# A change to a kernel

A Trainium2 kernel in raw Bass. Each change is traced through the code before it is run; then its result is given, and at the end why.

## The inputs

From the reference program:

~~~python
kernel_name = 'mk_flamingo_gated_d1_seqx_r8_35eb1a'
~~~

The reference program's inputs, by name, type and shape:

~~~text
x: float32 [32, 128, 128]
ctx_1024: float32 [32, 128, 128]
g_xattn: float32 [1]
g_ffn: float32 [1]
L0_ffn_in_proj_w: float32 [384, 128]
L0_ffn_in_proj_b: float32 [384]
L0_ffn_out_proj_w: float32 [128, 128]
L0_ffn_out_proj_b: float32 [128]
L0_ffn_gate_w: float32 [8, 128]
L0_ffn_gate_b: float32 [8]
L0_ffn_expert_w: float32 [8, 128, 128]
L0_ffn_expert_b: float32 [8, 128]
L0_ffn_ln1_w: float32 [128]
L0_ffn_ln1_b: float32 [128]
L0_ffn_ln2_w: float32 [128]
L0_ffn_ln2_b: float32 [128]
~~~

## The kernel

This version passes the check below. Parts that the changes do not touch are left out, as marked.

~~~python
from contextlib import ExitStack
import numpy as np
import concourse.bass as bass
from concourse import mybir
ALU = mybir.AluOpType
ACT = mybir.ActivationFunctionType
AX_X = mybir.AxisListType.X
F32 = mybir.dt.float32
BF16 = mybir.dt.bfloat16
P = 128
B = 32
H = 16
D = P // H
HS = H // 2
NE = 8
HALF = NE // 2
G = 2
W = G * P
GROUPS = B // G
TILES = G * 4
HEADS = 4
RING = 4
PARTS = 3
SLOTS = 7
Q_PART = (0, 1, 0, 1, 0, 1, 2)
K_PART = (0, 1, 2, 0, 1, 2, 0)
STACK = SLOTS + 1
LAG = 13
AV_LAG = LAG + 2
U_COPY = AV_LAG + 4
U_TURN = U_COPY + 1
U_NORM = U_COPY + 2
U_ADD = U_COPY + 3
UNITS = 2 * GROUPS
SEQS = UNITS * G
LAST_TILE = UNITS * TILES
FIRST_SLOT = -3 * TILES
END_SLOT = LAST_TILE + AV_LAG + 8
AHEAD = 4
EARLY, LATER = 4, 28
LATE_STEP = 9
SCALE = float(D) ** -0.5
EPS = 1e-5
MASKED = -1e30
def gated_block_kernel(nc, x, ctx_in, g_x, g_f, wq_t, wk_t, wv_t, wo_t, bq, bk, bv, bo,
                       gate_t, gate_b, exp_t, exp_b, ln1w, ln1b, ln2w, ln2b,
                       cos_t, sin_t, ident, identb, mask_qk, mask_kq, out):
    es = ExitStack()
    with es:
        def sb(name, shape, dt=F32):
            return es.enter_context(nc.sbuf_tensor(name, shape, dt))
        def sem(name):
            return es.enter_context(nc.semaphore(name))
        idf = sb("idf", [P, P])
        idb = sb("idb", [P, P], BF16)
        esel = sb("esel", [P, 2, P], BF16)
        mqk = sb("mqk", [P, P], BF16)
        mkq = sb("mkq", [P, P], BF16)
        wq = sb("wq", [P, P]); wk = sb("wk", [P, P]); wv = sb("wv", [P, P]); wo = sb("wo", [P, P])
        wqp = sb("wqp", [P, P]); wkp = sb("wkp", [P, P])
        bqs = sb("bqs", [P, 1]); bks = sb("bks", [P, 1]); bqsc = sb("bqsc", [P, 1])
        bvb = sb("bvb", [P, P]); bob = sb("bob", [P, P])
# ... lines 63 to 68 left out
        mhalf = sb("mhalf", [P, G])
        x_all = sb("x_all", [P, B, P]); c_all = sb("c_all", [P, B, P])
        xn2_all = sb("xn2_all", [P, B, P]); att_all = c_all
        qk = [sb(f"qk{i}", [P, HS, 2, W], BF16) for i in range(RING)]
        krow = sb("krow", [P, W], BF16)
        qrow = [sb(f"qrow{i}", [P, W], BF16) for i in range(2)]
        vaug = [sb(f"vaug{i}", [P, G, H, 48]) for i in range(RING)]
        stats = [sb(f"stats{i}", [P, G, 6]) for i in range(2)]; mv = [sb(f"mv{i}", [P, G, 2]) for i in range(2)]
        ve = sb("ve", [P, G]); rstd = sb("rstd", [P, G])
        xp = [sb(f"xp{i}", [P, G, P]) for i in range(2)]; cp = [sb(f"cp{i}", [P, G, P]) for i in range(2)]
        rc = sb("rc", [P, G, P]); rs = sb("rs", [P, G, P]); xr = sb("xr", [P, G, P])
        txr = sb("txr", [P, 2 * W])
        r32 = sb("r32", [P, 2 * W])
        part = [sb(f"part{i}", [P, 2 * PARTS, W], BF16) for i in range(2)]
        nm = [sb(f"nm{i}", [P, H]) for i in range(2)]
# ... lines 84 to 89 left out
        def ps(name, shape, dt=F32):
            return es.enter_context(nc.psum_tensor(name, shape, dt))
        s_bank = [ps(f"s_bank{i}", [P, 512]) for i in range(2)]
        st_bank = [ps(f"st_bank{i}", [P, 512]) for i in range(2)]
        u_bank = [ps(f"u_bank{i}", [P, 512]) for i in range(2)]
        t_bank = ps("t_bank", [P, 512])
        m_bank = ps("m_bank", [P, 512])
        m_bank_b = m_bank[:, :].bitcast(BF16)
        c_dma = sem("constants_loaded"); c_set = sem("constants_set"); c_tanh = sem("tanh_ready"); c_low = sem("lower_set")
        c_late = sem("later_constants_loaded"); c_l2 = sem("last_norm_gated"); c_w = sem("weights_permuted")
        c_zero = sem("rows_zeroed"); c_rows = sem("constant_rows_set"); c_krow = sem("constant_rows_stacked")
        x_in = [sem(f"x_loaded{i}") for i in range(AHEAD)]
        stat = sem("stats"); rstd_s = sem("rstd_steps"); ln = sem("ln_applied"); perm = sem("context_permuted")
        rope = sem("rope_steps"); vx = sem("x_values"); vy = sem("y_values")
        tr = sem("transposed"); txr_s = sem("y_inputs_t_copied"); proj = sem("y_qk_projected")
        vproj = sem("y_v_projected"); h0_s = sem("high_parts"); r_s = sem("rests_of_high")
        h1_s = sem("middle_parts"); h2_s = sem("low_parts")
        stk = [sem(f"stacks_written{i}") for i in range(RING)]; sc = sem("scores"); mx = sem("maxima")
        ms = sem("max_split_steps"); mt = sem("max_transposed"); mts_s = sem("max_t_copied")
# ... lines 109 to 111 left out
        res = sem("x_residual_added"); biased = sem("attention_bias_added")
        def in_x(u):
            return 0 <= u < GROUPS
        def in_y(u):
            return GROUPS <= u < UNITS
        def is_seq(q):
            return 0 <= q < SEQS
        def seq_at(n, delay):
            q, r = divmod(n - delay, 4)
            return q if r == 0 and is_seq(q) else None
        def pair(t, u):
            g = u % GROUPS
            return t[:, g * G:(g + 1) * G, :]
        def one(t, q):
            return t[:, q % B, :]
        def stacked(u):
            return 16 * STACK * (u // RING + 1)
        def high_parts(u):
            return u + 1 if u < GROUPS else 2 * (u + 1) - GROUPS
        def row(sp, dst, src, semaphore):
            n = src.shape[0]
            sp.dma_start(dst, src.rearrange("(o n) -> o n", o=1).broadcast_to([dst.shape[0], n])
                         ).then_inc(semaphore, 16)
        def load_inputs(sp, u):
            if u >= AHEAD:
                sp.wait_ge(x_in[u % AHEAD], 32 * (u // AHEAD))
            for dst, src in ((x_all, x), (c_all, ctx_in)):
                sp.dma_start(pair(dst, u), pair(src.rearrange("b s d -> s b d"), u)).then_inc(x_in[u % AHEAD], 16)
        def later_constants(sp, first, end):
            whole = ((mqk, mask_qk), (mkq, mask_kq), (wq, wq_t), (wk, wk_t),
                     (wv, wv_t), (wo, wo_t), (gwt, gate_t), (ewt, exp_t), (ebs, exp_b),
                     (cost, cos_t), (sint, sin_t))
            rows = ((bvb, bv), (bob, bo), (gbb, gate_b), (l1w, ln1w), (l1b, ln1b), (l2w, ln2w), (l2b, ln2b))
            columns = ((l1wc, ln1w), (l1bc, ln1b))
            for i in range(first, end):
                if i < 11:
                    dst, src = whole[i]
                    sp.dma_start(dst[:, :], src).then_inc(c_late, 16)
                elif i < 18:
                    dst, src = rows[i - 11]
                    row(sp, dst[:, :], src, c_late)
                elif i < 20:
                    dst, src = columns[i - 18]
                    sp.dma_start(dst[:, :], src.rearrange("(n o) -> n o", o=1)).then_inc(c_late, 16)
        def sp_attention(sp):
            def stacks(u, last_part):
                i = u % RING
                for slot in range(SLOTS):
                    rq, rk = Q_PART[slot], K_PART[slot]
                    if max(rq, rk) == last_part:
                        sp.dma_start(qk[i][slot:P:8, :, :, :],
                                     part[u % 2][:, rq:PARTS + rk + 1:PARTS + rk - rq, :]).then_inc(stk[i], 16)
            for s in range(FIRST_SLOT // TILES, UNITS):
                u = s + 2
                if 0 <= u < UNITS:
                    if u >= RING:
                        sp.wait_ge(st, (u - RING + 1) * TILES)
                    sp.dma_start(qk[u % RING][SLOTS:P:8, :, 0, :], qrow[in_y(u)][:, :]).then_inc(stk[u % RING], 16)
                    sp.wait_ge(h0_s, high_parts(u))
                    stacks(u, 0)
                    sp.wait_ge(h1_s, u + 1)
                    stacks(u, 1)
                    sp.wait_ge(h2_s, u + 1)
                    stacks(u, 2)
                if AHEAD <= s + 7 < GROUPS:
                    load_inputs(sp, s + 7)
                if 1 <= s <= 6:
                    later_constants(sp, 4 * (s - 1), min(4 * s, 20))
                if s == 5:
                    for half in range(2):
                        for block in range(2):
                            sp.dma_start(esel[64 * half:64 * half + 64, block, :],
                                         identb[64 * block:64 * block + 64, :]).then_inc(c_late, 16)
                if s == 6:
                    for dst, src in ((bqs, bq), (bks, bk)):
                        v = src.rearrange("(d hs half o) -> half d hs o", hs=HS, half=2, o=1)
                        for half in range(2):
                            sp.dma_start(dst[64 * half:64 * half + 64, :], v[half],
                                         allow_slow_non_contiguous=True).then_inc(c_late, 16)
        def pool_attention(pool):
            def normalised(u):
                pool.wait_ge(stat, (u + 1) * 4)
                if in_x(u - 1):
                    pool.wait_ge(ln, u * G)
                by = 1.0 / SCALE ** 2 if in_x(u) else 1.0
                pool.tensor_scalar(ve[:, :], mv[u % 2][:, :, 1], by, EPS * by, ALU.mult, ALU.add).then_inc(rstd_s, 1)
                pool.wait_ge(rstd_s, u * 2 + 1)
                pool.tensor_tensor(rstd[:, :], ve[:, :], mhalf[:, :], ALU.pow).then_inc(rstd_s, 1)
                pool.wait_ge(rstd_s, u * 2 + 2)
                if in_x(u):
                    return
                for b in range(G):
                    pool.tensor_scalar(one(xn2_all, u * G + b), one(x_all, u * G + b), mv[u % 2][:, b, 0:1],
                                       rstd[:, b:b + 1], ALU.subtract, ALU.mult).then_inc(ln, 1)
            def permute_context(u):
                pool.wait_ge(x_in[u % AHEAD], 32 * (u // AHEAD + 1))
                if u >= 2:
                    pool.wait_ge(tr, u - 1)
                pool.tensor_copy(cp[u % 2][:, :, :].rearrange("k b (x hs) -> k b x hs", hs=HS),
                                 pair(c_all, u).rearrange("k b (hs x) -> k b x hs", hs=HS)).then_inc(perm, 1)
            def rotate(u, step):
                k = (u - GROUPS) * 4
                pairs = pair(xn2_all, u).rearrange("q b (i e) -> q b i e", e=2)
                rot = rs[:, :, :].rearrange("q b (i e) -> q b i e", e=2)
                sg = sint[:, :].rearrange("q (i e) -> q i e", e=2)
                if step == 0:
                    pool.wait_ge(ln, (u + 1) * G)
                    pool.wait_ge(rope, k)
                    pool.tensor_tensor(rc[:, :, :], pair(xn2_all, u), cost[:, :].unsqueeze(1).broadcast_to([P, G, P]),
                                       ALU.mult).then_inc(rope, 1)
                elif step <= 2:
                    e = step - 1
                    pool.tensor_tensor(rot[:, :, :, e], pairs[:, :, :, 1 - e],
                                       sg[:, :, e].unsqueeze(1).broadcast_to([P, G, P // 2]),
                                       ALU.mult).then_inc(rope, 1)
                else:
                    pool.wait_ge(rope, k + 3)
                    pool.wait_ge(tr, u)
                    pool.tensor_tensor(xr[:, :, :], rc[:, :, :], rs[:, :, :], ALU.add).then_inc(rope, 1)
            def add_attention_bias(u):
                pool.wait_ge(tr, u + 1)
                pool.tensor_tensor(pair(xn2_all, u), pair(xn2_all, u), bob[:, :].unsqueeze(1).broadcast_to([P, G, P]),
                                   ALU.add).then_inc(biased, 1)
            def middle_part(u):
                pool.wait_ge(r_s, high_parts(u))
                pool.tensor_scalar(part[u % 2][:, 1:2 * PARTS:PARTS, :], r32[:, :].rearrange("c (o t) -> c o t", o=2), 1.0, 0.0,
                                   ALU.mult, ALU.add).then_inc(h1_s, 1)
            def low_part(u):
                pool.wait_ge(h1_s, u + 1)
                pool.tensor_tensor(part[u % 2][:, 2:2 * PARTS:PARTS, :], r32[:, :].rearrange("c (o t) -> c o t", o=2),
                                   part[u % 2][:, 1:2 * PARTS:PARTS, :], ALU.subtract).then_inc(h2_s, 1)
            def max_split(q):
                b = q % 2
# ... lines 245 to 248 left out
                if q >= 2:
                    pool.wait_ge(mt, q - 1)
                pool.tensor_scalar(to[:, :, 0, :], whole, 1.0, 0.0, ALU.mult, ALU.add).then_inc(ms, 1)
                pool.wait_ge(ms, 4 * q + 1)
                pool.tensor_tensor(rest, whole, to[:, :, 0, :], ALU.subtract).then_inc(ms, 1)
                pool.wait_ge(ms, 4 * q + 2)
                pool.tensor_scalar(to[:, :, 1, :], rest, 1.0, 0.0, ALU.mult, ALU.add).then_inc(ms, 1)
                pool.wait_ge(ms, 4 * q + 3)
                pool.tensor_tensor(to[:, :, 2, :], rest, to[:, :, 1, :], ALU.subtract).then_inc(ms, 1)
            def add_residual(q):
                pool.wait_ge(norm, q + 1)
                pool.tensor_tensor(one(x_all, q), one(x_all, q), ao[q % 2][:, :], ALU.add).then_inc(res, 1)
            for n in range(FIRST_SLOT, END_SLOT):
                s, t = divmod(n, TILES)
                if s == LATE_STEP and t == 0:
                    pool.wait_ge(c_late, 16 * LATER)
                q = seq_at(n, 4)
                if q is not None:
                    max_split(q)
                q = seq_at(n, U_ADD)
                if q is not None and q < B:
                    add_residual(q)
                if in_x(s + 3):
                    if t == 5:
                        normalised(s + 3)
                    if t == 6:
                        permute_context(s + 3)
                if in_y(s + 3):
                    if t == 2:
                        normalised(s + 3)
                    if 3 <= t <= 6:
                        rotate(s + 3, t - 3)
                if in_y(s + 2) and t == 1:
                    add_attention_bias(s + 2)
                if 0 <= s + 2 < UNITS:
                    if t == (4 if in_x(s + 2) else 6):
                        middle_part(s + 2)
                    if t == (5 if in_x(s + 2) else 7):
                        low_part(s + 2)
        def pe_attention(pe):
            def transpose_inputs(u):
                if in_x(u):
                    pe.wait_ge(ln, (u + 1) * G)
                    pe.wait_ge(perm, u + 1)
                    srcs = [xp[u % 2][:, 0, :], xp[u % 2][:, 1, :], cp[u % 2][:, 0, :], cp[u % 2][:, 1, :]]
                else:
                    pe.wait_ge(rope, (u - GROUPS + 1) * 4)
                    srcs = [xr[:, 0, :], xr[:, 1, :], one(xn2_all, u * G), one(xn2_all, u * G + 1)]
                if u > GROUPS:
                    pe.wait_ge(vy, u - GROUPS)
                elif u >= 1:
                    pe.wait_ge(r_s, high_parts(u - 1))
                for i, a in enumerate(srcs):
                    ins = pe.transpose(t_bank[:, i * P:(i + 1) * P], a, idf[:, :])
                ins.then_inc(tr, 1)
            def project(u):
                pe.wait_ge(txr_s, u - GROUPS + 1)
                pe.matmul(t_bank[:, 0:W], wqp[:, :], txr[:, 0:W], start=True, stop=True)
                pe.matmul(t_bank[:, W:2 * W], wkp[:, :], txr[:, 0:W], start=True, stop=True).then_inc(proj, 1)
            def project_v(u):
                pe.wait_ge(r_s, high_parts(u))
                for b in range(G):
                    ins = pe.matmul(t_bank[:, b * P:(b + 1) * P], txr[:, (G + b) * P:(G + b + 1) * P], wv[:, :],
                                    start=True, stop=True)
                ins.then_inc(vproj, 1)
            def triangle(bank, mask, block, half):
                rows = slice(64 * half, 64 * half + 64)
                to = bank[:, :].rearrange("p (j k) -> p j k", j=HEADS)[:, :, 64 * block:64 * block + 64]
                pe.matmul(to, esel[rows, block, :], mask[rows, rows].unsqueeze(1).broadcast_to([64, HEADS, 64]),
                          start=block == 0, stop=False, skip_group_check=True)
            def product(bank, n, j, keys_first):
                u, t = divmod(n, TILES)
                b, r, half = t // 4, (t % 4) // 2, t % 2
                rows = slice(64 * half, 64 * half + 64)
                q = qk[u % RING][rows, HEADS * r + j, 0, b * P:(b + 1) * P]
                k = qk[u % RING][rows, HEADS * r + j, 1, b * P:(b + 1) * P]
                masked = in_y(u)
                return pe.matmul(bank[:, j * P:(j + 1) * P], k if keys_first else q, q if keys_first else k,
                                 start=not masked, stop=True, skip_group_check=masked)
            def scores(n, m):
                if n is not None:
                    u, t = divmod(n, TILES)
                    if t == 0:
                        pe.wait_ge(stk[u % RING], stacked(u))
                    if n >= 2:
                        pe.wait_ge(mx, n - 1)
                if m is not None:
                    q, t = divmod(m, 4)
                    if t == 0:
                        pe.wait_ge(mrow[q % 2], 16 * (q // 2 + 1))
                    if m >= 2:
                        pe.wait_ge(ex, m - 1)
                mask_n = n is not None and in_y(n // TILES)
                mask_m = m is not None and in_y(m // TILES)
                for i in range(2):
                    if mask_n:
                        triangle(s_bank[n % 2], mqk, i, n % 2)
                    if mask_m:
                        triangle(st_bank[m % 2], mkq, i, m % 2)
                for j in range(HEADS):
                    if n is not None:
                        ins = product(s_bank[n % 2], n, j, False)
                        if j == HEADS - 1:
                            ins.then_inc(sc, 1)
                    if m is not None:
                        ins = product(st_bank[m % 2], m, j, True)
                        if j == HEADS - 1:
                            ins.then_inc(st, 1)
            def av(m):
                u, t = divmod(m, TILES)
                b, r, half = t // 4, (t % 4) // 2, t % 2
                pe.wait_ge(ex, m + 1)
                if t == 0:
                    if in_y(u):
                        pe.wait_ge(vy, u - GROUPS + 1)
                    else:
                        pe.wait_ge(vx, u + 1)
                if t % 4 == 0 and m >= TILES:
                    pe.wait_ge(norm, m // 4 - 1)
                for j in range(HEADS):
                    h = 2 * (HEADS * r + j) + half
                    v = vaug[u % RING][:, b, h, 16 * (1 - half):16 * (1 - half) + 32]
                    ins = pe.matmul(u_bank[b][32 * j:32 * j + 32, r * P:(r + 1) * P], v, pt[m % 4][:, j, :],
                                    start=half == 0, stop=half == 1, skip_group_check=True)
                ins.then_inc(av_s, 1)
            def transpose_max(q):
                pe.wait_ge(ms, 4 * q + 4)
                if q >= 1:
                    pe.wait_ge(mts_s, q)
                pe.transpose(m_bank_b[:, 0:P], mst[q >= B][q % 2][:, :], idb[:, :]).then_inc(mt, 1)
            def transpose_u(q):
                pe.wait_ge(ucopy, q + 1)
                for r in range(2):
                    ins = pe.transpose(u_bank[q % 2][:, W + r * P:W + (r + 1) * P], us[q % 2][:, r * P:(r + 1) * P],
                                       idf[:, :])
                ins.then_inc(ut, 1)
# ... lines 385 to 410 left out
        def act_attention(act):
# ... lines 412 to 425 left out
            def copy_inputs_t(u):
                act.wait_ge(tr, u + 1)
                if u > GROUPS:
                    act.wait_ge(vproj, u - GROUPS)
                act.activation(txr[:, :], t_bank[:, :], ACT.Copy).then_inc(txr_s, 1)
            def values(u):
                act.wait_ge(x_in[u % AHEAD], 32 * (u // AHEAD + 1))
                if u >= RING:
                    act.wait_ge(av_s, (u - RING + 1) * TILES)
                act.activation(vaug[u % RING][:, :, :, 16:16 + D],
                               pair(c_all, u).rearrange("k b (h d) -> k b h d", d=D), ACT.Copy).then_inc(vx, 1)
            def exp(m):
                act.wait_ge(st, m + 1)
                if m >= 4:
                    act.wait_ge(av_s, m - 3)
                act.activation(pt[m % 4][:, :, :].rearrange("k j q -> k (j q)"), st_bank[m % 2][:, :],
                               ACT.Exp).then_inc(ex, 1)
# ... lines 443 to 450 left out
            def copy_u(q):
                act.wait_ge(av_s, 4 * q + 4)
                if q >= 2:
                    act.wait_ge(ut, q - 1)
                act.activation(us[q % 2][:, :], u_bank[q % 2][:, 0:W], ACT.Copy).then_inc(ucopy, 1)
            for n in range(FIRST_SLOT, END_SLOT):
                s, t = divmod(n, TILES)
                if s == LATE_STEP and t == 0:
                    act.wait_ge(c_late, 16 * LATER)
                    for dst, src, by in ((wqp, wq, SCALE), (wkp, wk, 1.0)):
                        act.activation(dst[:, :].rearrange("i (half d hs) -> i half d hs", half=2, hs=HS),
                                       src[:, :].rearrange("i (d hs half) -> i half d hs", half=2, hs=HS),
                                       ACT.Copy, scale=by).then_inc(c_w, 1)
                    act.activation(bqsc[:, :], bqs[:, :], ACT.Copy, scale=SCALE).then_inc(c_w, 1)
                    act.wait_ge(c_w, 3)
# ... lines 466 to 482 left out
        def dve_attention(dve):
            def statistics(u):
                if in_x(u):
                    dve.wait_ge(x_in[u % AHEAD], 32 * (u // AHEAD + 1))
                else:
                    dve.wait_ge(res, (u - GROUPS + 1) * G)
                if u >= 2:
                    dve.wait_ge(ln, (u - 1) * G)
                for b in range(G):
                    dve.bn_stats(stats[u % 2][:, b, :], one(x_all, u * G + b)).then_inc(stat, 1)
                dve.wait_ge(stat, u * 4 + 2)
                for b in range(G):
                    dve.bn_aggr(mv[u % 2][:, b, :], stats[u % 2][:, b, :]).then_inc(stat, 1)
            def normalised(u):
                dve.wait_ge(rstd_s, u * 2 + 2)
                if u >= 2:
                    dve.wait_ge(tr, u - 1)
                for b in range(G):
                    dve.tensor_scalar(xp[u % 2][:, b, :].rearrange("q (x hs) -> q x hs", hs=HS),
                                      one(x_all, u * G + b).rearrange("q (hs x) -> q x hs", hs=HS),
                                      mv[u % 2][:, b, 0:1], rstd[:, b:b + 1],
                                      ALU.subtract, ALU.mult).then_inc(ln, 1)
            def rest_of_high(u):
                dve.wait_ge(h0_s, high_parts(u))
                if u >= 1:
                    dve.wait_ge(h2_s, u)
                if in_x(u):
                    dve.tensor_tensor(r32[:, :].rearrange("c (o t) -> c o t", o=2),
                                      t_bank[:, :].rearrange("c (o t) -> c o t", o=2),
                                      part[u % 2][:, 0:2 * PARTS:PARTS, :], ALU.subtract).then_inc(r_s, 1)
                else:
                    for o, bias in enumerate((bqsc, bks)):
                        dve.scalar_tensor_tensor(out=r32[:, o * W:(o + 1) * W], in0=t_bank[:, o * W:(o + 1) * W],
                                                 scalar=bias[:, 0:1], in1=part[u % 2][:, PARTS * o, :],
                                                 op0=ALU.add, op1=ALU.subtract).then_inc(r_s, 1)
            def values(u):
                dve.wait_ge(vproj, u - GROUPS + 1)
                dve.wait_ge(av_s, (u - RING + 1) * TILES)
                dve.tensor_tensor(vaug[u % RING][:, :, :, 16:16 + D],
                                  t_bank[:, 0:W].rearrange("k (b h d) -> k b h d", b=G, d=D),
                                  bvb[:, :].rearrange("k (h d) -> k h d", d=D).unsqueeze(1)
                                  .broadcast_to([P, G, H, D]), ALU.add).then_inc(vy, 1)
            def maxima(n):
                q, t = divmod(n, 4)
# ... lines 527 to 534 left out
            def normalise(q):
# ... lines 536 to 541 left out
                if q >= B:
                    dve.tensor_tensor(one(att_all, q).rearrange("q (h d) -> q h d", d=D),
                                      view[:, :, 0:D], rb, ALU.mult).then_inc(norm, 1)
                else:
                    if q >= 2:
                        dve.wait_ge(res, q - 1)
                    dve.scalar_tensor_tensor(out=ao[b][:, :].rearrange("q (h d) -> q h d", d=D),
                                             in0=view[:, :, 0:D], scalar=tg[:, 0:1], in1=rb,
                                             op0=ALU.mult, op1=ALU.mult).then_inc(norm, 1)
            for n in range(FIRST_SLOT, END_SLOT):
                s, t = divmod(n, TILES)
                if s == LATE_STEP and t == 0:
                    dve.wait_ge(c_late, 16 * LATER)
                    dve.wait_ge(c_w, 3)
                if 0 <= n < LAST_TILE:
# ... lines 557 to 561 left out
                    if t == 0:
                        normalised(s + 2)
                    if t == 3:
                        rest_of_high(s + 2)
                if in_x(s + 3) and t == 4:
                    statistics(s + 3)
                if in_y(s + 3) and t == 1:
                    statistics(s + 3)
                if in_y(s + 2):
                    if t == 4:
                        rest_of_high(s + 2)
                    if t == 7:
                        values(s + 2)
        def rstd_of(pool, v_in, v_eps, r_out, semaphore, k):
            pool.tensor_scalar(v_eps, v_in, 1.0, EPS, ALU.mult, ALU.add).then_inc(semaphore, 1)
            pool.wait_ge(semaphore, k + 1)
            pool.tensor_tensor(r_out, v_eps, mhalf[:, :], ALU.pow).then_inc(semaphore, 1)
        def two(name, shape):
            return [sb(f"{name}{i}", shape) for i in range(2)]
# ... lines 581 to 604 left out
        GATE = 11
        ACC = G * HALF
        ALL = 1 + 2 * G
        FIN = 3
        def z_steps(body):
            for s in range(-1, GROUPS + 5):
                body(s, s)
        def in_z(c, lag):
            return 0 <= c - lag < GROUPS
        def zpair(t, g):
            return t[:, g * G:(g + 1) * G, :]
        def z_sp(sp):
            def body(s, c):
                if in_z(c, 4):
                    sp.wait_ge(z_fin, (s - 3) * FIN)
                    if c > 4:
                        sp.wait_ge(z_out, (s - 4) * 16)
                    sp.dma_start(out.rearrange("b s d -> s b d")[:, (s - 4) * G:(s - 3) * G, :],
                                 zo[(c - 4) % 2][:, :, :]).then_inc(z_out, 16)
# ... lines 624 to 643 left out
            def transpose_n(g, gc):
                i = gc % 2
                pe.wait_ge(z_n, (g + 1) * G)
                for b in range(G):
                    ins = pe.transpose(t_bank[:, b * P:(b + 1) * P], zn[i][:, b, :], idf[:, :])
                ins.then_inc(z_nt, 1)
# ... lines 650 to 704 left out
        def z_act(act):
            def fetch(g, gc):
                i = gc % 2
                if gc >= 2:
                    act.wait_ge(z_ot, g - 1)
                act.activation(zat[i][:, :, :], zpair(att_all, g), ACT.Copy).then_inc(z_at, 1)
            def copy_att(g, gc):
                i = gc % 2
                act.wait_ge(z_ot, g + 1)
                if gc >= 2:
                    act.wait_ge(z_proj, g - 1)
                act.activation(zo_t[i][:, :], t_bank[:, 0:W], ACT.Copy).then_inc(z_otc, 1)
            def copy_x1(g, gc):
                i = gc % 2
                act.wait_ge(z_nt, g + 1)
                if gc >= 2:
                    act.wait_ge(z_y[1], g - 1)
                act.activation(zx1t[i][:, :], t_bank[:, 0:W], ACT.Identity, bias=l1bc[:, :],
                               scale=l1wc[:, :]).then_inc(z_x1c, 1)
            def gates_exp(g, gc):
                act.wait_ge(z_gate, g * GATE + 2)
                for b in range(G):
                    ins = act.activation(zp[:, b, :], zl[:, b, :], ACT.Exp, bias=zm[:, b:b + 1])
                ins.then_inc(z_exp, 1)
            def copy_gates(g, gc):
                i = gc % 2
                act.wait_ge(z_gt, g + 1)
                if gc >= 2:
                    act.wait_ge(z_yb, g - 1)
                act.activation(zgt[i][:, :], u_bank[0][0:NE, W:2 * W], ACT.Copy).then_inc(z_gtc, 1)
            def gate_experts(g, gc):
# ... lines 736 to 740 left out
                for b in range(G):
                    for e in range(HALF):
                        ins = act.activation(zyg[:, b, e, :], e_bank[b][1][:, e * P:(e + 1) * P], ACT.Copy,
                                             scale=zg[i][:, b, HALF + e:HALF + e + 1])
                ins.then_inc(z_yg, 1)
            def body(s, c):
                if in_z(c, 2):
# ... lines 748 to 756 left out
                    copy_gates(s - 2, c - 2)
            z_steps(body)
        def z_dve(dve):
            def attention_sum(g, gc):
                i = gc % 2
                dve.wait_ge(z_proj, g + 1)
                dve.tensor_tensor(zh[i][:, :, :], m_bank[:, 0:W].rearrange("q (b d) -> q b d", b=G),
                                  zpair(xn2_all, g), ALU.add).then_inc(z_h, 1)
                dve.wait_ge(z_h, g * H1 + 1)
                for b in range(G):
                    dve.bn_stats(zst[i][:, b, :], zh[i][:, b, :]).then_inc(z_h, 1)
                dve.wait_ge(z_h, g * H1 + 1 + G)
                for b in range(G):
                    dve.bn_aggr(zmv[i][:, b, :], zst[i][:, b, :]).then_inc(z_h, 1)
            def normalise1(g, gc):
                i = gc % 2
                dve.wait_ge(z_rs, (g + 1) * 2)
                if gc >= 2:
                    dve.wait_ge(z_nt, g - 1)
                    dve.wait_ge(z_x1, (g - 2) * 2 + 1)
                for b in range(G):
                    dve.tensor_scalar(zn[i][:, b, :], zh[i][:, b, :], zmv[i][:, b, 0:1], zrs[i][:, b:b + 1],
                                      ALU.subtract, ALU.mult).then_inc(z_n, 1)
            per_seq = [P, G, NE]
            def shift_logits(g, gc):
                k = g * GATE
                dve.wait_ge(z_lg, g + 1)
                dve.tensor_tensor(zl[:, :, :], u_bank[1][:, 0:G * NE].rearrange("q (b e) -> q b e", b=G),
                                  gbb[:, :].unsqueeze(1).broadcast_to(per_seq), ALU.add).then_inc(z_gate, 1)
                dve.wait_ge(z_gate, k + 1)
                dve.tensor_reduce(zm[:, :], zl[:, :, :], AX_X, ALU.max, negate=True).then_inc(z_gate, 1)
            def gating(g, gc):
                i = gc % 2
# ... lines 790 to 822 left out
            def all_experts(g, gc):
                k = g * ALL
                dve.wait_ge(z_yb, g + 1)
                if gc >= 1:
                    dve.wait_ge(z_y2s, g * G)
                dve.wait_ge(z_acc, (g + 1) * ACC)
                dve.tensor_tensor(zsum[:, :, :], u_bank[0][:, 0:W].rearrange("q (b d) -> q b d", b=G),
                                  zacc[gc % 2][(HALF - 1) % 2][:, :, :], ALU.add).then_inc(z_all, 1)
                dve.wait_ge(z_all, k + 1)
                for b in range(G):
                    dve.bn_stats(zst2[:, b, :], zsum[:, b, :]).then_inc(z_all, 1)
                dve.wait_ge(z_all, k + 1 + G)
                for b in range(G):
                    dve.bn_aggr(zmv2[:, b, :], zst2[:, b, :]).then_inc(z_all, 1)
            def normalise2(g, gc):
                dve.wait_ge(z_rs2, (g + 1) * 2)
                if gc >= 1:
                    dve.wait_ge(z_fin, (g - 1) * FIN + 1)
                for b in range(G):
                    dve.tensor_scalar(zy[:, b, :], zsum[:, b, :], zmv2[:, b, 0:1], zrs2[:, b:b + 1],
                                      ALU.subtract, ALU.mult).then_inc(z_y2s, 1)
            def body(s, c):
                if in_z(c, 2):
# ... lines 846 to 853 left out
                if in_z(c, 0):
                    attention_sum(s, c)
                if in_z(c, 3):
                    all_experts(s - 3, c - 3)
            z_steps(body)
        def z_pool(pool):
            def x1(g, gc):
                i = gc % 2
                pool.wait_ge(z_n, (g + 1) * G)
                pool.tensor_tensor(zw[:, :, :], zn[i][:, :, :], l1w[:, :].unsqueeze(1).broadcast_to([P, G, P]),
                                   ALU.mult).then_inc(z_x1, 1)
                pool.wait_ge(z_x1, g * 2 + 1)
                if gc >= 2:
                    pool.wait_ge(z_acc, (g - 2) * ACC + G)
                pool.tensor_tensor(zx1[i][:, :, :], zw[:, :, :], l1b[:, :].unsqueeze(1).broadcast_to([P, G, P]),
                                   ALU.add).then_inc(z_x1, 1)
            def final(g, gc):
                i = gc % 2
                k = g * FIN
                pool.wait_ge(z_y2s, (g + 1) * G)
                pool.tensor_tensor(zyw[:, :, :], zy[:, :, :], l2w[:, :].unsqueeze(1).broadcast_to([P, G, P]),
                                   ALU.mult).then_inc(z_fin, 1)
                pool.wait_ge(z_fin, k + 1)
                pool.tensor_tensor(zyb[:, :, :], zyw[:, :, :], l2b[:, :].unsqueeze(1).broadcast_to([P, G, P]),
                                   ALU.add).then_inc(z_fin, 1)
                pool.wait_ge(z_fin, k + 2)
                if gc >= 2:
                    pool.wait_ge(z_out, (g - 1) * 16)
                pool.tensor_tensor(zo[i][:, :, :], zyb[:, :, :], zpair(x_all, g), ALU.add).then_inc(z_fin, 1)
            def factor1(g, gc):
                i = gc % 2
                pool.wait_ge(z_h, (g + 1) * H1)
                if gc >= 2:
                    pool.wait_ge(z_n, (g - 1) * G)
                rstd_of(pool, zmv[i][:, :, 1], zve[i][:, :], zrs[i][:, :], z_rs, g * 2)
            def factor2(g, gc):
                pool.wait_ge(z_all, (g + 1) * ALL)
                rstd_of(pool, zmv2[:, :, 1], zve2[:, :], zrs2[:, :], z_rs2, g * 2)
            def body(s, c):
                if in_z(c, 4):
                    final(s - 4, c - 4)
                if in_z(c, 1):
                    x1(s - 1, c - 1)
                if in_z(c, 0):
                    factor1(s, c)
                if in_z(c, 3):
                    factor2(s - 3, c - 3)
            z_steps(body)
        e_bank = [[s_bank[0], s_bank[1]], [st_bank[0], st_bank[1]]]
        SETS = 2 + RING + 2 * G
        ROW_ZEROS = 7
        ROW_SETS = 10
        block = es.enter_context(nc.Block())
        @block.sync
        def _(sp):
# ... lines 909 to 911 left out
            row(sp, gates[:, 1:2], g_f, c_dma)
            sp.dma_start(idb[:, :], identb).then_inc(c_dma, 16)
            for u in range(1, AHEAD):
                load_inputs(sp, u)
# ... lines 916 to 944 left out
        def _(act):
            act.wait_ge(c_dma, 16 * EARLY)
            act.activation(tg[:, :], gates[:, :], ACT.Tanh).then_inc(c_tanh, 1)
            act.wait_ge(c_set, SETS)
            act_attention(act)
            act.wait_ge(norm, SEQS)
            z_act(act)
        @block.vector
        def _(dve):
            for t in [krow] + qrow:
                dve.memset(t[:, :], 0.0).then_inc(c_zero, 1)
            dve.memset(mhalf[:, :], -0.5).then_inc(c_set, 1)
            dve.memset(ztwo[:, :, :], -1.0).then_inc(c_set, 1)
            for i in range(RING):
# ... lines 959 to 961 left out
            for half in range(2):
                dve.memset(krow[64 * half:64 * half + 24, :], 1.0).then_inc(c_rows, 1)
                for b in range(G):
                    dve.memset(krow[64 * half + 32:64 * half + 40, b * P + 64:(b + 1) * P], MASKED).then_inc(c_rows, 1)
                    dve.memset(qrow[1][64 * half + 32:64 * half + 40, b * P:b * P + 64], 1.0).then_inc(c_rows, 1)
            for i in range(RING):
                dve.memset(vaug[i][:, :, :, 16 + D:17 + D], 1.0).then_inc(c_set, 1)
            dve.wait_ge(c_set, SETS)
            dve.wait_ge(c_tanh, 1)
            dve_attention(dve)
            dve.wait_ge(biased, GROUPS)
            z_dve(dve)
def kernel(**inputs):
    import ml_dtypes
    import concourse.bacc as _bacc
    from concourse.bass_utils import run_bass_kernel_spmd as _run
    a = {k: np.asarray(v) for k, v in inputs.items()}
    w_in, b_in = a["L0_ffn_in_proj_w"], a["L0_ffn_in_proj_b"]
    def rows_dh(w):
        return w.reshape((H, D) + w.shape[1:]).swapaxes(0, 1).reshape(w.shape)
    inv_freq = (1.0 / np.float32(10000.0) ** (np.arange(0, D, 2, dtype=np.float32) / np.float32(D))).astype(np.float32)
    angle = np.arange(P, dtype=np.float32)[:, None] * inv_freq[None, :]
    cos_t = np.tile(np.repeat(np.cos(angle), 2, axis=1), (1, H)).astype(np.float32)
    sign = np.tile(np.array([-1.0, 1.0], np.float32), D // 2)
    sin_t = np.tile(np.repeat(np.sin(angle), 2, axis=1) * sign, (1, H)).astype(np.float32)
    eye = np.eye(P, dtype=np.float32)
    later = np.triu(np.ones((P, P), np.float32), 1) * np.float32(MASKED)
    arrays = {
        "x": a["x"], "ctx_in": a["ctx_1024"], "g_x": a["g_xattn"], "g_f": a["g_ffn"],
        "wq_t": rows_dh(w_in[0:P]).T, "wk_t": rows_dh(w_in[P:2 * P]).T, "wv_t": w_in[2 * P:].T,
        "wo_t": a["L0_ffn_out_proj_w"].T,
        "bq": rows_dh(b_in[0:P]), "bk": rows_dh(b_in[P:2 * P]), "bv": b_in[2 * P:], "bo": a["L0_ffn_out_proj_b"],
        "gate_t": a["L0_ffn_gate_w"].T, "gate_b": a["L0_ffn_gate_b"],
        "exp_t": a["L0_ffn_expert_w"].transpose(2, 0, 1).reshape(P, NE * P), "exp_b": a["L0_ffn_expert_b"],
        "ln1w": a["L0_ffn_ln1_w"], "ln1b": a["L0_ffn_ln1_b"], "ln2w": a["L0_ffn_ln2_w"], "ln2b": a["L0_ffn_ln2_b"],
        "cos_t": cos_t, "sin_t": sin_t, "ident": eye, "identb": eye.astype(ml_dtypes.bfloat16),
        "mask_qk": later.astype(ml_dtypes.bfloat16), "mask_kq": later.T.astype(ml_dtypes.bfloat16),
    }
    nc = _bacc.Bacc("TRN2", target_bir_lowering=False, num_devices=1)
    feed, aps = {}, []
    for name, value in arrays.items():
        value = np.ascontiguousarray(value)
        feed[name] = value
        aps.append(nc.dram_tensor(name, value.shape, mybir.dt.from_np(value.dtype), kind="ExternalInput").ap())
    aps.append(nc.dram_tensor("out", (B, P, P), F32, kind="ExternalOutput").ap())
    gated_block_kernel(nc, *aps)
    return _run(nc, [feed], core_ids=[0]).results[0]["out"]
~~~

## The check

Each version is built for the chip and then run in the instruction-level simulator with its race detector on. The run must end, and the outputs must be finite and agree with the reference within bounds. A version can fail by a data race, a semaphore race, a deadlock, NaN or inf, wrong values, a read of memory that it has not written, or a refusal by the build. The simulator fills memory that was never written with NaN and refuses most reads of bytes that still belong to an earlier tile.

## Change 1, to the kernel above

~~~diff
--- before.py
+++ after.py
@@ -37,7 +37,7 @@
 FIRST_SLOT = -3 * TILES
 END_SLOT = LAST_TILE + AV_LAG + 8
 AHEAD = 4
-EARLY, LATER = 4, 28
+EARLY, LATER = 4, 24
 LATE_STEP = 9
 SCALE = float(D) ** -0.5
 EPS = 1e-5
@@ -53,7 +53,6 @@
             return es.enter_context(nc.semaphore(name))
         idf = sb("idf", [P, P])
         idb = sb("idb", [P, P], BF16)
-        esel = sb("esel", [P, 2, P], BF16)
         mqk = sb("mqk", [P, P], BF16)
         mkq = sb("mkq", [P, P], BF16)
         wq = sb("wq", [P, P]); wk = sb("wk", [P, P]); wv = sb("wv", [P, P]); wo = sb("wo", [P, P])
@@ -74,7 +73,7 @@
         qrow = [sb(f"qrow{i}", [P, W], BF16) for i in range(2)]
         vaug = [sb(f"vaug{i}", [P, G, H, 48]) for i in range(RING)]
         stats = [sb(f"stats{i}", [P, G, 6]) for i in range(2)]; mv = [sb(f"mv{i}", [P, G, 2]) for i in range(2)]
-        ve = sb("ve", [P, G]); rstd = sb("rstd", [P, G])
+        ve = [sb(f"ve{i}", [P, G]) for i in range(2)]; rstd = [sb(f"rstd{i}", [P, G]) for i in range(2)]
         xp = [sb(f"xp{i}", [P, G, P]) for i in range(2)]; cp = [sb(f"cp{i}", [P, G, P]) for i in range(2)]
         rc = sb("rc", [P, G, P]); rs = sb("rs", [P, G, P]); xr = sb("xr", [P, G, P])
         txr = sb("txr", [P, 2 * W])
@@ -99,7 +98,7 @@
         c_late = sem("later_constants_loaded"); c_l2 = sem("last_norm_gated"); c_w = sem("weights_permuted")
         c_zero = sem("rows_zeroed"); c_rows = sem("constant_rows_set"); c_krow = sem("constant_rows_stacked")
         x_in = [sem(f"x_loaded{i}") for i in range(AHEAD)]
-        stat = sem("stats"); rstd_s = sem("rstd_steps"); ln = sem("ln_applied"); perm = sem("context_permuted")
+        stat = sem("stats"); rstd_s = sem("rstd_steps"); ln = sem("ln_applied"); ln2 = sem("ln_second_applied"); perm = sem("context_permuted")
         rope = sem("rope_steps"); vx = sem("x_values"); vy = sem("y_values")
         tr = sem("transposed"); txr_s = sem("y_inputs_t_copied"); proj = sem("y_qk_projected")
         vproj = sem("y_v_projected"); h0_s = sem("high_parts"); r_s = sem("rests_of_high")
@@ -128,6 +127,8 @@
             return 16 * STACK * (u // RING + 1)
         def high_parts(u):
             return u + 1 if u < GROUPS else 2 * (u + 1) - GROUPS
+        def rows_done(u):
+            return (u + 1) * G if u < GROUPS else GROUPS * G + u - GROUPS + 1
         def row(sp, dst, src, semaphore):
             n = src.shape[0]
             sp.dma_start(dst, src.rearrange("(o n) -> o n", o=1).broadcast_to([dst.shape[0], n])
@@ -177,11 +178,6 @@
                     load_inputs(sp, s + 7)
                 if 1 <= s <= 6:
                     later_constants(sp, 4 * (s - 1), min(4 * s, 20))
-                if s == 5:
-                    for half in range(2):
-                        for block in range(2):
-                            sp.dma_start(esel[64 * half:64 * half + 64, block, :],
-                                         identb[64 * block:64 * block + 64, :]).then_inc(c_late, 16)
                 if s == 6:
                     for dst, src in ((bqs, bq), (bks, bk)):
                         v = src.rearrange("(d hs half o) -> half d hs o", hs=HS, half=2, o=1)
@@ -189,20 +185,19 @@
                             sp.dma_start(dst[64 * half:64 * half + 64, :], v[half],
                                          allow_slow_non_contiguous=True).then_inc(c_late, 16)
         def pool_attention(pool):
-            def normalised(u):
+            def deviation(u):
                 pool.wait_ge(stat, (u + 1) * 4)
-                if in_x(u - 1):
-                    pool.wait_ge(ln, u * G)
+                if u >= 2:
+                    pool.wait_ge(ln, rows_done(u - 2))
                 by = 1.0 / SCALE ** 2 if in_x(u) else 1.0
-                pool.tensor_scalar(ve[:, :], mv[u % 2][:, :, 1], by, EPS * by, ALU.mult, ALU.add).then_inc(rstd_s, 1)
+                pool.tensor_scalar(ve[u % 2][:, :], mv[u % 2][:, :, 1], by, EPS * by,
+                                   ALU.mult, ALU.add).then_inc(rstd_s, 1)
                 pool.wait_ge(rstd_s, u * 2 + 1)
-                pool.tensor_tensor(rstd[:, :], ve[:, :], mhalf[:, :], ALU.pow).then_inc(rstd_s, 1)
+                pool.tensor_tensor(rstd[u % 2][:, :], ve[u % 2][:, :], mhalf[:, :], ALU.pow).then_inc(rstd_s, 1)
+            def second_row(u):
                 pool.wait_ge(rstd_s, u * 2 + 2)
-                if in_x(u):
-                    return
-                for b in range(G):
-                    pool.tensor_scalar(one(xn2_all, u * G + b), one(x_all, u * G + b), mv[u % 2][:, b, 0:1],
-                                       rstd[:, b:b + 1], ALU.subtract, ALU.mult).then_inc(ln, 1)
+                pool.tensor_scalar(one(xn2_all, u * G + 1), one(x_all, u * G + 1), mv[u % 2][:, 1, 0:1],
+                                   rstd[u % 2][:, 1:2], ALU.subtract, ALU.mult).then_inc(ln2, 1)
             def permute_context(u):
                 pool.wait_ge(x_in[u % AHEAD], 32 * (u // AHEAD + 1))
                 if u >= 2:
@@ -215,7 +210,8 @@
                 rot = rs[:, :, :].rearrange("q b (i e) -> q b i e", e=2)
                 sg = sint[:, :].rearrange("q (i e) -> q i e", e=2)
                 if step == 0:
-                    pool.wait_ge(ln, (u + 1) * G)
+                    pool.wait_ge(ln, rows_done(u))
+                    pool.wait_ge(ln2, u - GROUPS + 1)
                     pool.wait_ge(rope, k)
                     pool.tensor_tensor(rc[:, :, :], pair(xn2_all, u), cost[:, :].unsqueeze(1).broadcast_to([P, G, P]),
                                        ALU.mult).then_inc(rope, 1)
@@ -228,10 +224,6 @@
                     pool.wait_ge(rope, k + 3)
                     pool.wait_ge(tr, u)
                     pool.tensor_tensor(xr[:, :, :], rc[:, :, :], rs[:, :, :], ALU.add).then_inc(rope, 1)
-            def add_attention_bias(u):
-                pool.wait_ge(tr, u + 1)
-                pool.tensor_tensor(pair(xn2_all, u), pair(xn2_all, u), bob[:, :].unsqueeze(1).broadcast_to([P, G, P]),
-                                   ALU.add).then_inc(biased, 1)
             def middle_part(u):
                 pool.wait_ge(r_s, high_parts(u))
                 pool.tensor_scalar(part[u % 2][:, 1:2 * PARTS:PARTS, :], r32[:, :].rearrange("c (o t) -> c o t", o=2), 1.0, 0.0,
@@ -270,21 +262,25 @@
                     add_residual(q)
                 if in_x(s + 3):
                     if t == 5:
-                        normalised(s + 3)
+                        deviation(s + 3)
                     if t == 6:
                         permute_context(s + 3)
                 if in_y(s + 3):
+                    if t == 1:
+                        second_row(s + 3)
+                        rotate(s + 3, 0)
                     if t == 2:
-                        normalised(s + 3)
-                    if 3 <= t <= 6:
-                        rotate(s + 3, t - 3)
-                if in_y(s + 2) and t == 1:
-                    add_attention_bias(s + 2)
+                        rotate(s + 3, 1)
+                        rotate(s + 3, 2)
                 if 0 <= s + 2 < UNITS:
-                    if t == (4 if in_x(s + 2) else 6):
+                    if t == (4 if in_x(s + 2) else 5):
                         middle_part(s + 2)
-                    if t == (5 if in_x(s + 2) else 7):
+                    if t == (5 if in_x(s + 2) else 6):
                         low_part(s + 2)
+                if in_y(s + 3) and t == 5:
+                    rotate(s + 3, 3)
+                if in_y(s + 4) and t == 7:
+                    deviation(s + 4)
         def pe_attention(pe):
             def transpose_inputs(u):
                 if in_x(u):
@@ -313,18 +309,23 @@
                 ins.then_inc(vproj, 1)
             def triangle(bank, mask, block, half):
                 rows = slice(64 * half, 64 * half + 64)
-                to = bank[:, :].rearrange("p (j k) -> p j k", j=HEADS)[:, :, 64 * block:64 * block + 64]
-                pe.matmul(to, esel[rows, block, :], mask[rows, rows].unsqueeze(1).broadcast_to([64, HEADS, 64]),
-                          start=block == 0, stop=False, skip_group_check=True)
-            def product(bank, n, j, keys_first):
+                outs = slice(64 * block, 64 * block + 64)
+                to = bank[outs, :].rearrange("p (j k) -> p j k", j=HEADS)[:, :, outs]
+                pe.matmul(to, idb[rows, rows], mask[rows, rows].unsqueeze(1).broadcast_to([64, HEADS, 64]),
+                          start=True, stop=False, skip_group_check=True)
+            def product(bank, n, j, keys_first, quarters):
                 u, t = divmod(n, TILES)
                 b, r, half = t // 4, (t % 4) // 2, t % 2
                 rows = slice(64 * half, 64 * half + 64)
                 q = qk[u % RING][rows, HEADS * r + j, 0, b * P:(b + 1) * P]
                 k = qk[u % RING][rows, HEADS * r + j, 1, b * P:(b + 1) * P]
+                fixed, moving = (k, q) if keys_first else (q, k)
+                to = bank[:, j * P:(j + 1) * P]
                 masked = in_y(u)
-                return pe.matmul(bank[:, j * P:(j + 1) * P], k if keys_first else q, q if keys_first else k,
-                                 start=not masked, stop=True, skip_group_check=masked)
+                for outs in (slice(0, 64), slice(64, P)) if quarters else (slice(0, P),):
+                    ins = pe.matmul(to[outs, :], fixed[:, outs], moving,
+                                    start=not masked, stop=True, skip_group_check=masked)
+                return ins
             def scores(n, m):
                 if n is not None:
                     u, t = divmod(n, TILES)
@@ -340,6 +341,7 @@
                         pe.wait_ge(ex, m - 1)
                 mask_n = n is not None and in_y(n // TILES)
                 mask_m = m is not None and in_y(m // TILES)
+                quarters = n is None or mask_n
                 for i in range(2):
                     if mask_n:
                         triangle(s_bank[n % 2], mqk, i, n % 2)
@@ -347,11 +349,11 @@
                         triangle(st_bank[m % 2], mkq, i, m % 2)
                 for j in range(HEADS):
                     if n is not None:
-                        ins = product(s_bank[n % 2], n, j, False)
+                        ins = product(s_bank[n % 2], n, j, False, quarters)
                         if j == HEADS - 1:
                             ins.then_inc(sc, 1)
                     if m is not None:
-                        ins = product(st_bank[m % 2], m, j, True)
+                        ins = product(st_bank[m % 2], m, j, True, quarters)
                         if j == HEADS - 1:
                             ins.then_inc(st, 1)
             def av(m):
@@ -487,7 +489,9 @@
                 else:
                     dve.wait_ge(res, (u - GROUPS + 1) * G)
                 if u >= 2:
-                    dve.wait_ge(ln, (u - 1) * G)
+                    dve.wait_ge(ln, rows_done(u - 2))
+                if in_y(u - 2):
+                    dve.wait_ge(ln2, u - 2 - GROUPS + 1)
                 for b in range(G):
                     dve.bn_stats(stats[u % 2][:, b, :], one(x_all, u * G + b)).then_inc(stat, 1)
                 dve.wait_ge(stat, u * 4 + 2)
@@ -500,8 +504,12 @@
                 for b in range(G):
                     dve.tensor_scalar(xp[u % 2][:, b, :].rearrange("q (x hs) -> q x hs", hs=HS),
                                       one(x_all, u * G + b).rearrange("q (hs x) -> q x hs", hs=HS),
-                                      mv[u % 2][:, b, 0:1], rstd[:, b:b + 1],
+                                      mv[u % 2][:, b, 0:1], rstd[u % 2][:, b:b + 1],
                                       ALU.subtract, ALU.mult).then_inc(ln, 1)
+            def first_row(u):
+                dve.wait_ge(rstd_s, u * 2 + 2)
+                dve.tensor_scalar(one(xn2_all, u * G), one(x_all, u * G), mv[u % 2][:, 0, 0:1],
+                                  rstd[u % 2][:, 0:1], ALU.subtract, ALU.mult).then_inc(ln, 1)
             def rest_of_high(u):
                 dve.wait_ge(h0_s, high_parts(u))
                 if u >= 1:
@@ -565,8 +573,10 @@
                         rest_of_high(s + 2)
                 if in_x(s + 3) and t == 4:
                     statistics(s + 3)
+                if in_y(s + 4) and t == 5:
+                    statistics(s + 4)
                 if in_y(s + 3) and t == 1:
-                    statistics(s + 3)
+                    first_row(s + 3)
                 if in_y(s + 2):
                     if t == 4:
                         rest_of_high(s + 2)
@@ -760,6 +770,7 @@
             def attention_sum(g, gc):
                 i = gc % 2
                 dve.wait_ge(z_proj, g + 1)
+                dve.wait_ge(biased, g + 1)
                 dve.tensor_tensor(zh[i][:, :, :], m_bank[:, 0:W].rearrange("q (b d) -> q b d", b=G),
                                   zpair(xn2_all, g), ALU.add).then_inc(z_h, 1)
                 dve.wait_ge(z_h, g * H1 + 1)
@@ -857,6 +868,9 @@
                     all_experts(s - 3, c - 3)
             z_steps(body)
         def z_pool(pool):
+            def attention_bias(g):
+                pool.tensor_tensor(zpair(xn2_all, g), zpair(xn2_all, g), bob[:, :].unsqueeze(1).broadcast_to([P, G, P]),
+                                   ALU.add).then_inc(biased, 1)
             def x1(g, gc):
                 i = gc % 2
                 pool.wait_ge(z_n, (g + 1) * G)
@@ -896,6 +910,8 @@
                     x1(s - 1, c - 1)
                 if in_z(c, 0):
                     factor1(s, c)
+                if in_z(c, -1):
+                    attention_bias(s + 1)
                 if in_z(c, 3):
                     factor2(s - 3, c - 3)
             z_steps(body)
@@ -969,7 +985,6 @@
             dve.wait_ge(c_set, SETS)
             dve.wait_ge(c_tanh, 1)
             dve_attention(dve)
-            dve.wait_ge(biased, GROUPS)
             z_dve(dve)
 def kernel(**inputs):
     import ml_dtypes
~~~

### Trace

1. Hunks in order.
- `LATER` goes from 28 to 24; `esel` and its four DMAs go.
- `ve` and `rstd` become pairs indexed by `u % 2`.
- Semaphore `ln2` and helper `rows_done` are new.
- Pool: `normalised` splits into `deviation` and `second_row`. `rotate` step 0 gets new waits, `add_attention_bias` goes, slots move.
- PE: `triangle` uses `idb`, writes one partition half, and has `start=True` for both blocks. `product` may split into two 64-partition matmuls (`quarters`).
- DVE: `statistics` waits change, `first_row` is new, y statistics move one step earlier.
- z phase: `attention_sum` waits `biased`, `attention_bias` is in `z_pool`, and the wait `biased, GROUPS` goes.

2. Does 24 match the loads? `later_constants` covers i = 0..19, which is 20 DMAs. `bqs` and `bks` by two halves add 4. The total is 24, where the old one was 20+4+4 = 28. The wait `16 * LATER` = 384 needs every DMA, so it closes exactly. `esel` gives back 512 bytes per partition, while the second `ve` and `rstd` are 8 data bytes each.

3. Is `idb` written before PE reads it? It is loaded with `c_dma`, and `transpose_max` already reads it in early x units, far before n = 128. PE's entry wait is in left-out lines, but the first masked tile follows those transposes. The claim therefore rests on an order the same queue needed earlier.

4. Triangle values. Formerly `esel[64*half+r, block, c]` was `identb[64*block+r, c]`, so the output at partition 64*block+r was mask row r, with zeros elsewhere. Now `idb[rows, rows]` is a 64x64 identity with K = 64 and M = 64. The output is `bank[outs]`, columns `outs` of each of four heads, shape [64, 4, 64], and the moving operand is [64, 4, 64]. The diagonal blocks match; the zeros in the off-diagonal blocks are no longer written.

5. Can the second `start=True` wipe block 0, or leave off-diagonals stale? The Trainium skill's PSUM page says the clear covers the whole bank times the 32-partition quadrants written. Block 0 clears quadrants 0 and 1 and sets columns 0-63 of each head. Block 1 clears quadrants 2 and 3 and sets columns 64-127. `product` with `start=False` on partitions 0-63 adds at columns 0-63 and overwrites at 64-127. The lower half mirrors that. Both halves hold score plus diagonal mask, and the `krow`/`qrow` rows still supply the cross-block mask.

6. Is a masked tile ever issued unsplit? `quarters = n is None or mask_n`. With LAG 13, m = 128 comes with n = 141, which is masked. At the tail n is None. At n = 128, m = 115 is an x tile and is split with `start=True`; each head's matmul clears bits only, and nothing accumulates afterwards. Even an unsplit masked product would use the same bits.

7. Do different row tiles meet in one bank? `s_bank[n % 2]` takes half = t % 2 = n % 2, since TILES is 8. The triangle uses the same half, so bank 0 sees row tile 0 only and bank 1 row tile 64 only; `st_bank` behaves alike with m. Column tiles write disjoint partitions. `ins` returned is the second quarter of head 3, and the TensorE page of the Trainium skill states that matmuls complete in program order. So `sc` and `st` cover all quarters. Waits on `mx` and `ex` still precede the triangles.

8. `ln` counts. x units add 2 each by DVE: `rows_done(15)` = 32. `first_row(16)` makes 33 = 32 + 16 - 16 + 1. Unit 31 gives 48. DVE issues `normalised(15)` at s=13, t=0 and `first_row(16)` at s=13, t=1. One engine increments `ln` and Pool alone increments `ln2`, so no wait is met by a foreign increment.

9. `mv` and `stats` reuse. `statistics(2)` at s=-1 waits ln 2, given at s=-2. `statistics(16)` at s=12, t=5 waits ln 30, given at s=12, t=0. `statistics(17)` at s=13, t=5 waits 32. `statistics(18)` at s=14, t=5 waits ln 33 and ln2 1, which are both readers of `mv[0]` for unit 16. The last, `statistics(31)`, is at s=27. Its residual wait is 32; q = 31 is added at n = 146, before n = 221.

10. `ve` and `rstd` reuse. `deviation(u)` waits `rows_done(u - 2)`; DVE's reader followed `rstd_s` 2(u-2)+2, so both writes of u-2 are done. Pool's own reader `second_row(u-2)` was awaited by `rotate` step 0 through `ln2`. Dropping the final `rstd_s` wait from `deviation` leaves 2u+1 requiring 2u earlier increments plus the new one. `second_row` and `first_row` wait 2u+2, so pow has completed.

11. Are the two rows ready for their readers? `rotate` step 0 waits both `ln` and `ln2`, and PE waits `rope` 4(u-15), which follows. Row 1 reads `x_all` that Pool itself changed: `stat` carries DVE's wait on `res`, so that same-engine read is ordered.

12. Moved Pool slots. Step order for s=13: `second_row(16)`, rotate 0, then 1 and 2, then rotate 3 at t=5 waiting `rope` 3 and `tr` 16. `middle_part(15)` at t=4 already needs the result after transpose 15. For later s, `middle_part(s+2)` at t=5 waits DVE's `rest_of_high` at t=4, which needs project(s+2), fed by `rope` from the previous step. It asks nothing of Pool behind its own slot at t=5; `h2_s` of the previous unit was issued a step before. Pool's t=1 wait needs DVE slot t=1, whose `normalise` needs residuals from n - 7 or earlier. No cycle shows in the printed lines; the PE and ACT slot order is left out.

13. Does the bias overwrite `xn2_all` before its readers end? PE's last read is transpose 31. `middle_part(31)` waits `r_s`, which follows high part 31, the projection, `txr_s` and `tr` 32. Pool's own rotate reads were awaited by `rope` k+3. `first_row` and `second_row` were awaited in step 0. `bob` is covered by the `c_late` wait. So `attention_bias(0)` is ordered.

14. z-phase count and cycle. `z_steps` begins at s = -1, giving g = 0, and s = 14 gives g = 15: 16 increments. `attention_sum(g)` waits g + 1. At s = 0 Pool runs `factor1(0)`, which needs `attention_sum(0)` and so bias 0, already issued at -1; then bias 1 follows. At s = k, bias k+1 follows final(k-4), x1(k-1) and factor1(k), which need DVE work of c ≤ k by the lags; DVE's exact body order is partly left out. Bias k+1 is ahead of `factor2(k-3)`, so it does not need `all_experts(k-3)`.

15. Losing the wait `biased, GROUPS`: `biased` ≥ 1 now itself follows all Pool attention work, since Pool issues it only in `z_pool`. The first printed DVE write there, `zh`, is behind it.

16. Weighing: no fault was found. The riskiest new access is the masked product over off-diagonal columns whose bits must be clear; `start=True` on each 64-partition half with `outs` closes it. The next riskiest is the late bias write, closed by `pool.wait_ge(r_s, high_parts(u))` for unit 31. The forecast is that the version passes, with residual doubt in left-out slot orders.

Verdict before the run: it passes the check (chance of passing: 85 in 100).

### Result

The version passed the check. It also gave the right result on a Trainium2 chip.

## Why change 1 passed

A near version failed with a semaphore race:

~~~text
SemaphoreRace: Pool (I-1034) increments semaphore 116:ln_applied from 32 to 33 and is not ordered after PE (I-3819)'s wait for it >= 32, which can be met by DVE (I-11408) (incremented it to 31), DVE (I-11409) (incremented it to 32) and also by DVE (I-11408) (incremented it to 31) and this update: on hardware the wait may pass after either.
~~~

From that version to this one:

~~~diff
--- before.py
+++ after.py
@@ -99,5 +99,5 @@
         c_zero = sem("rows_zeroed"); c_rows = sem("constant_rows_set"); c_krow = sem("constant_rows_stacked")
         x_in = [sem(f"x_loaded{i}") for i in range(AHEAD)]
-        stat = sem("stats"); rstd_s = sem("rstd_steps"); ln = sem("ln_applied"); perm = sem("context_permuted")
+        stat = sem("stats"); rstd_s = sem("rstd_steps"); ln = sem("ln_applied"); ln2 = sem("ln_second_applied"); perm = sem("context_permuted")
         rope = sem("rope_steps"); vx = sem("x_values"); vy = sem("y_values")
         tr = sem("transposed"); txr_s = sem("y_inputs_t_copied"); proj = sem("y_qk_projected")
@@ -128,4 +128,6 @@
         def high_parts(u):
             return u + 1 if u < GROUPS else 2 * (u + 1) - GROUPS
+        def rows_done(u):
+            return (u + 1) * G if u < GROUPS else GROUPS * G + u - GROUPS + 1
         def row(sp, dst, src, semaphore):
             n = src.shape[0]
@@ -187,5 +189,5 @@
                 pool.wait_ge(stat, (u + 1) * 4)
                 if u >= 2:
-                    pool.wait_ge(ln, (u - 1) * G)
+                    pool.wait_ge(ln, rows_done(u - 2))
                 by = 1.0 / SCALE ** 2 if in_x(u) else 1.0
                 pool.tensor_scalar(ve[u % 2][:, :], mv[u % 2][:, :, 1], by, EPS * by,
@@ -196,5 +198,5 @@
                 pool.wait_ge(rstd_s, u * 2 + 2)
                 pool.tensor_scalar(one(xn2_all, u * G + 1), one(x_all, u * G + 1), mv[u % 2][:, 1, 0:1],
-                                   rstd[u % 2][:, 1:2], ALU.subtract, ALU.mult).then_inc(ln, 1)
+                                   rstd[u % 2][:, 1:2], ALU.subtract, ALU.mult).then_inc(ln2, 1)
             def permute_context(u):
                 pool.wait_ge(x_in[u % AHEAD], 32 * (u // AHEAD + 1))
@@ -209,5 +211,6 @@
                 sg = sint[:, :].rearrange("q (i e) -> q i e", e=2)
                 if step == 0:
-                    pool.wait_ge(ln, (u + 1) * G)
+                    pool.wait_ge(ln, rows_done(u))
+                    pool.wait_ge(ln2, u - GROUPS + 1)
                     pool.wait_ge(rope, k)
                     pool.tensor_tensor(rc[:, :, :], pair(xn2_all, u), cost[:, :].unsqueeze(1).broadcast_to([P, G, P]),
@@ -487,5 +490,7 @@
                     dve.wait_ge(res, (u - GROUPS + 1) * G)
                 if u >= 2:
-                    dve.wait_ge(ln, (u - 1) * G)
+                    dve.wait_ge(ln, rows_done(u - 2))
+                if in_y(u - 2):
+                    dve.wait_ge(ln2, u - 2 - GROUPS + 1)
                 for b in range(G):
                     dve.bn_stats(stats[u % 2][:, b, :], one(x_all, u * G + b)).then_inc(stat, 1)
~~~

The place most likely to break is PE's `pe.wait_ge(ln, (u + 1) * G)` for u = 15, a wait for 32. DVE's `normalised(15)` brings `ln` from 30 to 32, one increment per row of `xp[1]`.

In the near version `second_row(16)` on Pool also incremented `ln`. Before it Pool had waited for `ln` only up to 30, in `deviation(16)` (`(u - 1) * G`), and for `rstd_s` 34. Nothing ordered that increment after PE's wait, or after DVE's increment to 32. It could turn 31 into 32 and release the transposes before the second row was written. This is the message's second set: DVE (I-11408) to 31 "and also" the Pool update (I-1034).

Here `.then_inc(ln2, 1)` moves Pool's increment to its own semaphore. DVE alone raises `ln`: 32 at unit 15, 33 at unit 16, 48 at unit 31. `rows_done` matches those counts, and `rotate` step 0 and `statistics` wait for Pool's row through `ln2`.

The kernel before the change also incremented `ln` from Pool for y units. It was protected by `if in_x(u - 1):` with `pool.wait_ge(ln, u * G)`, which is 32 for u = 16. The rule comes from the message: a wait must not be satisfiable by a different, unordered increment.

The trace in hindsight. The forecast was right. Step 8 decided it: it recounts `ln` as 32, 33 and 48 and notes that DVE alone raises `ln` and Pool alone `ln2`. It does not name PE's wait for 32 at unit 15, the wait that the near version's message names. Steps 9 to 11 close the reuse and the two-row reads with correct values. Step 3 (the `idb` load), step 6 (pairing m = 128 with n = 141), step 12 (PE and ACT slots) and step 14 (DVE's body order) rest partly on left-out lines. The pass in the simulator and the correct chip result settle those doubts for the inputs run.

To carry over. When work that increments a shared semaphore is split between two engines, check for each wait on it whether the second engine's increment can arrive before the first engine's last one. A removed or lowered wait ahead of that increment, or a separate semaphore with recounted values, decides the case.
